# A change to a kernel

A Trainium2 kernel in raw Bass for eight cores. Each change is traced through the code before it is run; then its result is given, and at the end why.

## The inputs

From the reference program:

~~~python
kernel_name = 'mk_vit_tower_postln_d1_tok_img256_r4_b70ae5'
~~~

The reference program's inputs, by name, type and shape, before any split over the cores:

~~~text
x: float32 [128, 64, 64, 3]
L0_tok_fc0_w: float32 [3, 32]
L0_tok_fc0_b: float32 [32]
L0_tok_sw0: float32 [32, 32, 20, 20]
L0_tok_cw0: float32 [32, 32]
L0_tok_cb0: float32 [32]
L0_tok_sw1: float32 [32, 32, 20, 20]
L0_tok_cw1: float32 [32, 32]
L0_tok_cb1: float32 [32]
L0_tok_sw2: float32 [32, 32, 20, 20]
L0_tok_cw2: float32 [32, 32]
L0_tok_cb2: float32 [32]
L0_tok_sw3: float32 [32, 32, 20, 20]
L0_tok_cw3: float32 [32, 32]
L0_tok_cb3: float32 [32]
L0_tok_fc1_w: float32 [32, 64]
L0_tok_fc1_b: float32 [64]
L0_tok_fc2_w: float32 [64, 1]
L0_tok_fc2_b: float32 [1]
L0_attn_Wk: float32 [64, 64]
L0_attn_Wv: float32 [64, 64]
L0_attn_Wr: float32 [64, 64]
L0_attn_Wo: float32 [64, 64]
L0_attn_Wk_ffn: float32 [64, 256]
L0_attn_Wv_ffn: float32 [256, 64]
L0_attn_Wr_ffn: float32 [64, 64]
L0_attn_g1: float32 [64]
L0_attn_b1: float32 [64]
L0_attn_g2: float32 [64]
L0_attn_b2: float32 [64]
L0_attn_spatial_decay: float32 [64]
L0_attn_spatial_first: float32 [64]
L0_ffn_W1: float32 [64, 256]
L0_ffn_b1: float32 [256]
L0_ffn_Wg: float32 [256, 8]
L0_ffn_bg: float32 [8]
L0_ffn_Wd: float32 [8, 256, 64]
L0_ffn_bd: float32 [8, 64]
~~~

## The kernel

This version passes the check below. Parts that the changes do not touch are left out, as marked.

~~~python
from contextlib import ExitStack
import numpy as np
import concourse.bass as bass
from concourse import mybir
F32 = mybir.dt.float32
ALU = mybir.AluOpType
ACT = mybir.ActivationFunctionType
AX = mybir.AxisListType
B, HW, CH, MODES, LAYERS = 128, 64, 32, 20, 4
G = 16
CORES = B // G
PAIRS, QUADS = G // 2, G // 4
J = 4
OCTS = PAIRS // J
OCT = 2 * HW * HW
KR = 2 * MODES
HID, E = 256, 8
T64, CT = HW, HW
TOK, TILES = G * HW // 2, G * HW // 128
TAIL_W = (("ident", 128), ("wk", 128), ("wv", 128), ("wr", 128), ("wo", 128), ("wr_f", 128), ("wk_f", 2 * HID), ("w1", 2 * HID),
          ("wv_f", 2 * CT), ("wg", 2 * E), ("wd", 2 * E * CT), ("b1m", 2), ("bd", TOK), ("bg", TILES * E), ("rank", TILES * E),
          ("g1", 1), ("b1", 1), ("g2", 1), ("b2", 1), ("decay", 1), ("first", 1), ("eps", 1))
TAIL_WORDS = sum(words for name, words in TAIL_W)
NEG = -1e38
FC2_COLS = 15 + 32
FC = 128 + FC2_COLS
W_MODES = list(range(0, MODES, 2)) + list(range(1, MODES, 2))
def dft_tables():
    k, n = np.arange(MODES), np.arange(HW)
    ang = 2 * np.pi * np.outer(n, k) / HW
    cos, sin = np.cos(ang) / 8, np.sin(ang) / 8
    over_w = np.zeros((J, HW // 2, 2, 2, MODES // 2, 2, 2))
    over_h = np.zeros((2, HW, 2, 2, MODES))
    back_h = np.zeros((128, 2, 2, 4, 8))
    back_w = np.zeros((128, 2, HW))
    twice = np.where(k == 0, 1.0, 2.0)[:, None]
    for i in range(2):
        over_h[i, :, 0, 0], over_h[i, :, 0, 1] = cos, -sin
        over_h[i, :, 1, 0], over_h[i, :, 1, 1] = sin, cos
        rows = back_h[64 * i:64 * i + KR].reshape(4, 2, 5, 2, 2, 4, 8)
        c6, s6 = (a.T.reshape(4, 5, 4, 2, 8).transpose(0, 1, 3, 2, 4) for a in (cos, sin))
        rows[:, 0, :, :, 0], rows[:, 1, :, :, 0] = c6, -s6
        rows[:, 0, :, :, 1], rows[:, 1, :, :, 1] = s6, c6
        back_w[64 * i:64 * i + MODES, i], back_w[64 * i + 32:64 * i + 32 + MODES, i] = (twice * cos.T)[W_MODES], (-twice * sin.T)[W_MODES]
    for i in range(J):
        for odd in range(2):
            over_w[i, :, odd, 0, :, i // 2, i % 2], over_w[i, :, odd, 1, :, i // 2, i % 2] = cos[:32, odd::2], -sin[:32, odd::2]
    return {"t_over_w": over_w.reshape(128, J * KR), "t_over_h": over_h.reshape(128, 2 * KR),
            "t_back_h": back_h.reshape(128, 128),
            "t_back_w": back_w.reshape(128, 128),
            "t_quads": np.repeat(np.eye(4), CH, axis=0), "t_ones": (np.arange(128) % CH == 24).astype(float).reshape(128, 1)}
def build(nc, t, out):
    with ExitStack() as ctx:
        def sem(name):
            return ctx.enter_context(nc.semaphore(name))
        MODE_WORDS = CH // 2 * KR * G + 2 * 5 * MODES * CH
        fc0_w = ctx.enter_context(nc.sbuf_tensor("fc0_parts", [128, 256], F32))[:, :]
        WORDS = 53208 - 256 - MODE_WORDS
        arena = ctx.enter_context(nc.sbuf_tensor("arena", [128, WORDS], F32))
        with nc.sbuf_tensor("modes", [128, MODE_WORDS], F32) as modes:
            pass
        parts = ctx.enter_context(nc.sbuf_tensor("parts", [128, MODE_WORDS], F32))
        ps = ctx.enter_context(nc.psum_tensor("ps", [128, 8, 512], F32))
        top = [0]
        def take(n):
            top[0] += n
            assert top[0] <= WORDS, top
            return arena[:, top[0] - n:top[0]]
        over_w, over_h, back_h, back_w = take(J * KR), take(2 * KR), take(128), take(128)
        cwb = take(129)
        cw, cb = cwb[:, 0:128], cwb[:, 128:129]
        biases = take(3)
        fc0_b, fc1_b, fc2_b = (biases[:, i:i + 1] for i in range(3))
        x = take(OCTS * OCT)
        TW = 4096
        T = [take(TW), take(TW)]
        gel = [modes[:, 1024 * i:1024 * i + 1024] for i in range(8)] + [T[0][:, 1024 * (i % 4):1024 * (i % 4) + 1024] for i in range(24)]
        XT = take(4096)
        Xt = [XT[:, 1024 * i:1024 * i + 1024] for i in range(4)] + [T[0][:, 1024 * i:1024 * i + 1024] for i in range(2)]
        Z = arena[:, top[0] - 8192:top[0]]
        Y = modes[:, 0:CH // 2 * KR * G]
        VW = MODES * CH
        V = [T[0][:, VW * g:VW * g + VW] for g in range(5)] + [Y[:, 8192 + VW * g:8192 + VW * g + VW] for g in range(3)]
        ZS = [Y[:, 0:8192], Z]
        SW = 5 * 8 * CH
        stage = take(SW)
        SF = 5 * MODES * CH
        S = modes[:, MODE_WORDS - 2 * SF:MODE_WORDS - SF]
        W = [take(8 * 128) for a in range(5)] + [T[1][:, a * 1024:(a + 1) * 1024] for a in range(4)] + [T[0][:, 2560:3584]]
        W_ALL = arena[:, top[0] - 5 * 1024:top[0]]
# ... lines 91 to 94 left out
        XQ = MODE_WORDS - SF
# ... lines 96 to 100 left out
        SLOTS = 4
# ... lines 102 to 105 left out
        NCONST = 4
# ... lines 107 to 115 left out
        staged, w_spread, a_spread = [sem(f"staged{i}") for i in range(3)], sem("w_spread"), sem("a_spread")
        mix_ps, s_sb = sem("mix_ps"), sem("s_sb")
        v_loaded, v_first = [sem(f"v_loaded{i}") for i in range(PAIRS)], sem("v_first")
        z_ps, z_dve, o_ps = sem("z_ps"), sem("z_dve"), sem("o_ps")
# ... lines 120 to 132 left out
        def bank(i):
            return ps[:, i, :]
        Y_RING, F2_PAIRS, S_RING, Z_PAIRS = (4, 5, 6, 7), (0, 2), (4, 5, 6, 7), (4, 6)
        OUT_PAIRS, LAST_PAIRS = (0, 2) * 5 + (4, 6, 0, 2, 4, 6), (0, 2) * 8
        HID_RING, EX_RING, TP_BANKS = (0, 1, 2, 4), (3, 5, 6), ((0, 7), (6, 0), (6, 0))
        WARM_FIRST = 10
        WARM = (3, 1, 11, 3, 1, 4, 1, 1)
        FC_ORDER = tuple(range(0, 16, 2)) + tuple(range(1, 16, 2)) + tuple(range(16, 32))
        FC1_PAIRS, FC2_BANK = (4, 6) * 4 + (4, 6, 2) * 8, 0
        def fc_block(n):
            return G * (n % 2) + n // 2
        def r(ap):
            return ap.bitcast(mybir.dt.float32r)
        def out_pair(l, n):
            return (LAST_PAIRS if l == LAYERS - 1 else OUT_PAIRS)[n]
        def bank8(i):
            return ps[:, i, :].rearrange("p (h w) -> p h w", h=8)
        def load_x(eng):
            for s in range(SLOTS):
                src = t["x"][s // 2, :, 2048 * (s % 2):2048 * (s % 2) + 2048].rearrange("p (q f) -> q p f", q=4)
                eng.dma_start(xq[:, 512 * s:512 * s + 512], src).then_inc(xin_loaded[s], 16)
        def x0_half(s, i, half):
            h0 = 32 * (s % 2) + 16 * half
            return x[:, s // 2 * OCT:(s // 2 + 1) * OCT].rearrange("p (h i w) -> p i h w", h=HW, i=2)[:, i, h0:h0 + 16, :]
        def x0_psum(g, half):
            b = X0_BANKS[g] + 2 * half
            return ps[:, b:b + 2, :].rearrange("p b (h w) -> p (b h) w", w=HW)
        def xcols(c, i):
            o, k = divmod(c, 8)
            return x[:, o * OCT:(o + 1) * OCT].rearrange("p (h i w) -> p i h w", h=HW, i=2)[:, i, 8 * k:8 * k + 8, :]
        ACT_SPREADS = {7: 4, 12: 6}
        POOL_SPREADS = {n: i + 1 for i, n in enumerate(n for n in range(15) if n not in ACT_SPREADS)}
        def x_rows(l, u, hh):
            return (l - 1) * 32 + 24 + 16 * (u // 2) + 8 * (hh + 1)
        FOLDS = [(u, hh) for u in range(2) for hh in range(2)] + [(u, hh) for hh in range(2) for u in (2, 3)]
        TURNS = (0, 1, 2, 3, 4, 6, 5, 7)
        DVE_FOLDS = (12, 13)
        def half_sums(eng, ops, l, q, done):
            e, odd = l * 16 + q, q % 2
            u, hh = FOLDS[q // 2]
            if q >= 6:
                eng.wait_ge(t_sb, l * 16 + 2 * TURNS.index((q - 6) // 2) + q % 2 + 1)
            else:
                eng.wait_ge(t_sb, l * 16)
            eng.wait_ge(x_ready, x_rows(l, u, hh))
            src = x[:, u // 2 * OCT:(u // 2 + 1) * OCT].rearrange(
                "p (h i v w) -> p i v h w", h=HW, i=2, v=2)[:, u % 2, :, 32 * hh:32 * hh + 32, :]
            ops.tensor_tensor(halves[e % 6].rearrange("p (h w) -> p h w", w=32), src[:, 0], src[:, 1],
                              ALU.subtract if odd else ALU.add).then_inc(done, 1)
        def spread(n, by_act=False):
            tt, a = divmod(n, 5)
            Q = 4 if tt < 2 else 2
# ... lines 185 to 194 left out
        def s_part(s, tt, a):
            return s[:, a * 640:a * 640 + 640].rearrange("p (o y) -> p o y", o=CH)[:, :, 8 * tt:min(8 * tt + 8, MODES)]
        def z_pair(n):
            return Z_PAIRS[n % 2]
        def z_turn(n):
            g, oh = divmod(n, 2)
            j0 = 4 * (g // 2 % 2) + g % 2
            dst = ZS[g // 4].rearrange("p (h j o e) -> p j o h e", h=16, j=8, e=2)
            return dst[:, j0:j0 + 3:2, 16 * oh:16 * oh + 16], ps[:, z_pair(n):z_pair(n) + 2, :]
        def load_v(eng, g, c0=0, c1=VW, loaded=None):
            for kk in range(2):
                p0 = 4 * (g // 2) + 2 * kk + g % 2
                src = S[p0:p0 + 113:16, :].rearrange("p (a f) -> p a f", a=5)[:, :, c0:c1]
                eng.dma_start(V[g][64 * kk:64 * kk + KR, c0:c1], src).then_inc(loaded or v_loaded[g], 16)
        tail_w = W_ALL[:, 0:TAIL_WORDS]
        c0, cut = 0, {}
# ... lines 211 to 214 left out
        (dev, hT, decay_t, v_sb, r_sb, top_now, carry_e, new_e, past_e, now_e,
         past_p, now_v, den, x1, hx, r2_sb, vf_sb, moe, res) = bufs[:19]
        kk, hid = x[:, 19 * TOK:23 * TOK], x[:, 23 * TOK:27 * TOK]
        o_all, q_all, p_all = (x[:, 27 * TOK + (TOK + 8) * i:27 * TOK + (TOK + 8) * i + TOK + 1] for i in range(3))
        hid_hi, hid_lo, wd_hi, wd_lo = (parts[:, i:i + n] for i, n in ((0, 2048), (2048, 2048), (4096, 1024), (5120, 1024)))
        PROD, POOL_SUMS = (E + 1) * CT, TILES - 2
        ACT_PRODUCTS = (3, 6)
# ... lines 222 to 228 left out
        def starts(ap):
            return ap.rearrange("p (q t) -> p q t", t=T64)[:, :, 0:1]
        def by_row(ap):
            return ap.rearrange("p (m h) -> p h m", h=4)
        def by_tile(ap):
            return ap.rearrange("p (h m) -> p h m", h=4)
        def part(ap, h):
            return ap[:, 128 * h:128 * h + 128]
        def products(n):
            acts = len([m for m in ACT_PRODUCTS if m <= n])
            return (prod_act, acts) if n in ACT_PRODUCTS else (prod_sb, n + 1 - acts)
        def gated_tile(n):
            return 2 * (n % 4) + n // 4
        def tail_tensor(pe):
            mm = nc.tensor.matmul
            def keep_warm(n):
                for _ in range(n):
                    mm(bank(3), cut["ident"], cut["wd"][:, 0:TOK], start=True, stop=True)
            def turn(i, src):
                for h in range(4):
                    pe.wait_ge(ln_in, 2 * i + h // 2 + 1)
                    ins = nc.tensor.transpose(part(bank(TP_BANKS[i][h // 2]), h % 2), part(src, h), cut["ident"])
                    if h % 2:
                        ins.then_inc(tp_ps, 1)
            def hidden(w, filled):
                for i in range(2):
                    for m in range(2):
                        c = HID * i + 128 * m
                        mm(bank(HID_RING[2 * i + m]), cut[w][:, c:c + 128], hT, start=True, stop=True).then_inc(filled, 1)
            pe.wait_ge(tail_loaded, 16)
            keep_warm(WARM[0])
            turn(0, dev)
            keep_warm(WARM[1])
            pe.wait_ge(hT_sb, 2)
            for b, w in ((1, "wk"), (2, "wv"), (4, "wr")):
                mm(bank(b), cut[w], hT, start=True, stop=True).then_inc(kvr_ps, 1)
            keep_warm(WARM[2])
            pe.wait_ge(y_in, 1)
            for h in range(4):
                mm(part(bank(5), h), by_row(past_p)[:, h], cut["wo"], start=True, stop=True).then_inc(wo_ps, 1)
            keep_warm(WARM[3])
            turn(1, dev)
            keep_warm(WARM[4])
            pe.wait_ge(hT_sb, 4)
            hidden("wk_f", kf_ps)
            for h in range(4):
                mm(part(bank(7), h), part(hT, h), cut["wr_f"], start=True, stop=True).then_inc(r2_ps, 1)
            for i in range(2):
                pe.wait_ge(kk_sb, 2 * i + 2)
                for h in range(4):
                    for m in range(2):
                        c = 64 * (2 * h + i)
                        f = TOK * (2 * i + m)
                        ins = mm(bank(5)[:, c:c + 64], part(kk[:, f:f + TOK], h), cut["wv_f"][:, 64 * m:64 * m + 64],
                                 start=m == 0, stop=m == 1)
            ins.then_inc(vf_ps, 1)
            keep_warm(WARM[5])
            turn(2, dev)
            keep_warm(WARM[6])
            pe.wait_ge(hT_sb, 6)
            hidden("w1", w1_ps)
            keep_warm(WARM[7])
            for i in range(2):
                pe.wait_ge(hid_sb, 2 * i + 2)
                for h in range(4):
                    for m in range(2):
                        k, f = 2 * h + i, TOK * (2 * i + m)
                        ins = mm(bank(7)[:, E * k:E * k + E], part(hid[:, f:f + TOK], h), cut["wg"][:, E * m:E * m + E],
                                 start=m == 0, stop=m == 1)
            ins.then_inc(lg_ps, 1)
            pe.wait_ge(wd_split, 4)
            for n in range(TILES):
# ... lines 301 to 305 left out
                for m in range(2):
                    f, w = TOK * (2 * i + m), slice(TOK * m, TOK * m + TOK)
                    hi, lo = (r(part(a[:, f:f + TOK], h)) for a in (hid_hi, hid_lo))
                    mm(o, hi, r(wd_hi[:, w]), start=m == 0, stop=False)
                    mm(o, hi, r(wd_lo[:, w]), start=False, stop=False)
                    ins = mm(o, lo, r(wd_hi[:, w]), start=False, stop=m == 1)
                ins.then_inc(ex_ps, 1)
                if n == 1:
                    pe.wait_ge(gates_in, 1)
                    nc.tensor.transpose(bank(0)[0:64, 0:128], gate, cut["ident"]).then_inc(gT_ps, 1)
                    mm(bank(1), cut["ident"], dev, start=True, stop=False)
                    pe.wait_ge(gT_sb, 1)
                    mm(bank(1), gT[0:64, :], cut["bd"][0:64, :], start=False, stop=True).then_inc(bd_ps, 1)
        def tail_scalar(act):
            tables = [0]
            def table(f):
                nc.scalar.activation(spare[:, tables[0]:tables[0] + 1], cut["eps"], f)
                tables[0] += 1
            def norm(i):
                act.wait_ge(var_in, i + 1)
                nc.scalar.activation(rstd, mv.rearrange("p (k s) -> p k s", s=2)[:, :, 1], ACT.Sqrt,
                                     bias=cut["eps"]).then_inc(std_in, 1)
            def turned(i, dst, gain=1.0, bias=0.0):
                for k in range(2):
                    act.wait_ge(tp_ps, 2 * i + k + 1)
                    src = bank(TP_BANKS[i][k])[:, 0:256].rearrange("p (h m) -> p h m", h=2)
                    nc.scalar.activation(dst[:, 2 * k:2 * k + 2], src, ACT.Identity, scale=gain, bias=bias).then_inc(hT_sb, 1)
# ... lines 333 to 350 left out
            for f in range(4):
                act.wait_ge(kf_ps, f + 1)
                nc.scalar.activation(kk[:, TOK * f:TOK * f + TOK], bank(HID_RING[f]), ACT.Relu).then_inc(relu_sb, 1)
            act.wait_ge(r2_ps, 4)
            nc.scalar.activation(r2_sb, bank(7), ACT.Sigmoid).then_inc(sig_sb, 1)
# ... lines 356 to 379 left out
        def tail_gpsimd(pool):
            pool.wait_ge(tail_loaded, 16)
            pool.wait_ge(ht_sb, 1)
            for m in range(2):
                w = slice(TOK * m, TOK * m + TOK)
                nc.gpsimd.tensor_tensor(r(wd_hi[:, w]), cut["wd"][:, w], zero.to_broadcast([128, TOK]),
                                        ALU.add).then_inc(wd_split, 1)
# ... lines 387 to 408 left out
        def tail_vector(dve):
            steps, norms = [0], [0]
            def step(ins):
                steps[0] += 1
                ins.then_inc(dve_step, 1)
                dve.wait_ge(dve_step, steps[0])
            tt, stt = nc.vector.tensor_tensor, nc.vector.scalar_tensor_tensor
            reduce = nc.vector.tensor_reduce
            def tile(ap, k):
                return ap[:, CT * k:CT * k + CT]
            def moments(src, k):
                return nc.vector.bn_stats(bn[:, 6 * k:6 * k + 6], tile(src, k))
            def aggregate(k):
                return nc.vector.bn_aggr(mv[:, 2 * k:2 * k + 2], bn[:, 6 * k:6 * k + 6])
            def tiles(ap):
                return ap.rearrange("p (k c) -> p k c", c=CT)
            def normalise(src, dst, done):
                norms[0] += 1
                dve.wait_ge(var_in, norms[0])
                means = mv.rearrange("p (k s) -> p k s", s=2)[:, :, 0:1]
                tt(tiles(dst), tiles(src), means.to_broadcast([128, TILES, CT]), ALU.subtract).then_inc(centred, 1)
                dve.wait_ge(std_in, norms[0])
                step(nc.vector.reciprocal(rstd, rstd))
                dve.wait_ge(centred, norms[0])
                for i in range(2):
                    half, k = dst[:, TOK // 2 * i:TOK // 2 * (i + 1)], slice(TILES // 2 * i, TILES // 2 * (i + 1))
                    scale = rstd[:, k].rearrange("p (k o) -> p k o", o=1).to_broadcast([128, TILES // 2, CT])
                    tt(tiles(half), tiles(half), scale, ALU.mult).then_inc(done, 1)
            def layer_norm(src, dst, done):
                for k in range(TILES):
                    ins = moments(src, k)
                step(ins)
                for k in range(TILES):
                    ins = aggregate(k)
                ins.then_inc(var_in, 1)
                normalise(src, dst, done)
# ... lines 445 to 482 left out
            for f in range(4):
                dve.wait_ge(relu_sb, f + 1)
                k = kk[:, TOK * f:TOK * f + TOK]
                tt(k, k, k, ALU.mult).then_inc(kk_sb, 1)
            dve.wait_ge(vf_ps, 1)
# ... lines 488 to 492 left out
            for f in range(4):
                c = slice(TOK * f, TOK * f + TOK)
                dve.wait_ge(hid_sb, f + 1)
                step(nc.vector.tensor_copy(r(hid_hi[:, c]), hid[:, c]))
                tt(r(hid_lo[:, c]), hid[:, c], hid_hi[:, c], ALU.subtract).then_inc(hid_lo_sb, 1)
            def te(ap):
                return ap.rearrange("p (k e) -> p k e", e=E)
            def over_e(ap):
                return ap.rearrange("p (k o) -> p k o", o=1).to_broadcast([128, TILES, E])
# ... lines 502 to 514 left out
            def product(n):
                k = gated_tile(n)
                dve.wait_ge(ex_ps, n + 1)
                tt(prod[k][:, CT:PROD].rearrange("p (e c) -> p e c", e=E), bank(EX_RING[n % 3]).rearrange("p (e c) -> p e c", e=E),
                   gate[:, E * k:E * k + E].rearrange("p (e o) -> p e o", o=1).to_broadcast([128, E, CT]),
                   ALU.mult).then_inc(prod_sb, 1)
            def expert_sum(n):
                k = gated_tile(n)
                dve.wait_ge(bd_sb, 1)
                if n < POOL_SUMS:
                    dve.wait_ge(summed, n + 1)
                else:
                    dve.wait_ge(*products(n))
                m = 1 + (E // 2 if n < POOL_SUMS else E)
                step(reduce(tile(moe, k), prod[k][:, 0:CT * m].rearrange("p (e c) -> p c e", e=m), AX.X, ALU.add))
                step(moments(moe, k))
                return aggregate(k)
            product(0)
            dve.wait_ge(gT_ps, 1)
            nc.vector.tensor_copy(gT[0:64, :], bank(0)[0:64, 0:128]).then_inc(gT_sb, 1)
            product(1)
            for n in range(2, TILES):
                if n not in ACT_PRODUCTS:
                    product(n)
                expert_sum(n - 2)
            expert_sum(TILES - 2)
            expert_sum(TILES - 1).then_inc(var_in, 1)
            normalise(moe, res, out_ready)
        @block.gpsimd
        def _(pool):
            pool.dma_start(biases, t["fc_b"]).then_inc(biases_loaded, 16)
            pool.dma_start(quads, t["t_quads"]).then_inc(quads_loaded, 16)
            nc.gpsimd.memset(zero, 0.0).then_inc(gated, 1)
            pool.wait_ge(gated, 1)
            def fold(l, quarters):
                for q in quarters:
                    half_sums(pool, nc.gpsimd, l, q, halves_sb)
            pool.wait_ge(quads_loaded, 16)
            pool.wait_ge(staged[0], 16)
            for n in range(5):
                spread(n)
            for l in range(LAYERS):
                pool.wait_ge(staged[1], l * 16 + 16)
                pool.wait_ge(y_ps, l * 32 + 32)
                for n in (5, 6, 8, 9):
                    spread(n)
                pool.wait_ge(staged[2], l * 16 + 16)
                for n in (10, 11, 13, 14):
                    pool.wait_ge(mix_ps, l * 15 + n - 9)
                    spread(n)
                if l + 1 < LAYERS:
                    pool.wait_ge(staged[0], l * 16 + 32)
                    for n in range(5):
                        spread(n)
                    pool.wait_ge(v_first, 32 * (l + 1))
                    for g in range(PAIRS):
                        pool.wait_ge(v_loaded[g], 32 * (l + 1))
                    fold(l + 1, [q for q in range(16) if q not in DVE_FOLDS])
            tail_gpsimd(pool)
        @block.sync
        def _(sp):
            load_x(sp)
            for dst, name in ((over_w, "t_over_w"), (over_h, "t_over_h"),
                              (back_h, "t_back_h"), (back_w, "t_back_w")):
                sp.dma_start(dst, t[name]).then_inc(consts, 16)
            sp.dma_start(stage, t["sw"][0, 0:128]).then_inc(staged[0], 16)
            sp.wait_ge(w_spread, 5)
            sp.dma_start(stage, t["sw"][0, 128:256]).then_inc(staged[1], 16)
            for l in range(LAYERS):
                if l:
                    sp.wait_ge(x_ready, l * 32 + 24)
                sp.dma_start(cwb, t["cwb"][l]).then_inc(layer_w, 16)
                sp.wait_ge(w_spread, l * 13 + 9)
                sp.wait_ge(a_spread, l * 6 + 4)
                sp.dma_start(stage[0:64, :], t["sw"][l, 256:320]).then_inc(staged[2], 16)
                sp.wait_ge(s_sb, l * 15 + 15)
                load_v(sp, 0, 0, VW // 2, v_first)
                load_v(sp, 0, VW // 2, VW)
                for g in range(2, PAIRS):
                    load_v(sp, g)
                sp.wait_ge(w_spread, l * 13 + 13)
                if l + 1 < LAYERS:
                    sp.wait_ge(a_spread, l * 6 + 6)
                    sp.dma_start(stage, t["sw"][l + 1, 0:128]).then_inc(staged[0], 16)
                    sp.wait_ge(w_spread, l * 13 + 18)
                    sp.dma_start(stage, t["sw"][l + 1, 128:256]).then_inc(staged[1], 16)
            sp.wait_ge(mix_ps, LAYERS * 15)
            sp.dma_start(tail_w, t["tail_w"]).then_inc(tail_loaded, 16)
            sp.wait_ge(v_first, 32 * LAYERS)
            for g in range(PAIRS):
                sp.wait_ge(v_loaded[g], 32 * LAYERS)
            sp.dma_start(fc_raw, t["fc_w"]).then_inc(fc_loaded, 16)
            for i in range(2):
                sp.dma_start(fc2_w[1][64 * i:64 * i + 64, :], t["fc_w"][64 - 64 * i:128 - 64 * i, 128:FC]).then_inc(fc_loaded, 16)
            for i in range(2):
                c = slice(TOK // 2 * i, TOK // 2 * (i + 1))
                sp.wait_ge(out_ready, i + 1)
                sp.dma_start(out[:, c], res[:, c]).then_inc(stored, 16)
            sp.wait_ge(stored, 32)
        @block.tensor
        def _(pe):
            mm = nc.tensor.matmul
            pe.wait_ge(idle_ready, 1)
            for n in range(WARM_FIRST):
                mm(bank(1), idle[:, 0:128], idle, start=True, stop=True)
            pe.wait_ge(fc0_negated, 1)
            def fold0(g):
                s, i = FOLD0[g]
                pe.wait_ge(xq_ready, s + 1)
                for odd in range(2):
                    for v in range(2):
                        for q in range(4):
                            rows = slice(32 * q, 32 * q + 32)
                            o = bank(FOLD0_BANKS[g] + q)[:, 256 * odd:256 * odd + 256].rearrange("p (h w) -> p h w", w=32)
                            w = (fc0_n if odd and v else fc0_w)[rows, 128 * i:128 * i + 128]
                            src = xq[rows, 512 * s:512 * s + 512].rearrange("p (h v w) -> p v h w", v=2, w=32)[:, v]
                            m = mm(o, w, src, start=v == 0, stop=v == 1)
                m.then_inc(fold0_ps, 1)
            def x0(g):
                s, i = X0_ORDER[g]
                for q in range(4):
                    rows = slice(32 * q, 32 * q + 32)
                    m = mm(bank(X0_BANKS[g] + q), fc0_w[rows, 128 * i:128 * i + 128], xq[rows, 512 * s:512 * s + 512],
                           start=True, stop=True)
                m.then_inc(x0_ps, 1)
            def fc1(k):
                if k == 4:
                    pe.wait_ge(x_ready, 144)
                if k == 5:
                    pe.wait_ge(x_ready, 152)
                if k:
                    pe.wait_ge(g_sb, 2 * k if k < 5 else 2 * k - 1)
                for j in range(4):
                    for e in (2 * k, 2 * k + 1):
                        rows, a, c0 = slice(32 * j, 32 * j + 32), (j + e) % 2, 512 * fc_block(FC_ORDER[e])
                        ins = mm(bank(FC1_PAIRS[e] + j // 2)[64 * a:64 * a + 64, :], fc1_w[rows, 64 * (j % 2):64 * (j % 2) + 64],
                                 x[rows, c0:c0 + 512], start=True, stop=True)
                ins.then_inc(fc1_ps, 1)
            def fc2(b):
                for half in range(2):
                    for v in (2 * b, 2 * b + 1):
                        e, q = FC_ORDER.index(v), 2 * half + v % 2
                        ins = mm(bank(FC2_BANK)[32 * q:32 * q + 32, :], fc2_w[e % 2][:, 15 - b:47 - b],
                                 gel[e][:, 512 * half:512 * half + 512], start=b == 0, stop=b == G - 1)
                ins.then_inc(fc2_ps, 1)
            fold0(0)
            fold0(1)
            for g in range(2, 5):
                pe.wait_ge(t_sb, 2 * g - 2)
                fold0(g)
            for l in range(LAYERS):
                pe.wait_ge(consts, 16 * NCONST)
                for u in range(4):
                    if l == 0 and u == 2:
                        pe.wait_ge(t_sb, 10)
                        fold0(5)
                        pe.wait_ge(y_sb, 16)
                        fold0(6)
                        pe.wait_ge(t_sb, 12)
                        fold0(7)
                    pe.wait_ge(t_sb, l * 16 + 4 * (u + 1) if l else (8, 8, 14, 16)[u])
                    for k in range(8):
                        n = 8 * u + k
                        if l and n in (0, 2):
                            pe.wait_ge(x_ready, l * 32 + 22 + n)
                        if n >= 4:
                            pe.wait_ge(y_sb, l * 32 + n - 3)
                        for c in range(2):
                            o = bank(Y_RING[n % 4])[:, 160 * c:160 * c + 160].rearrange("p (x v m) -> p x v m", x=2, v=2)
                            for odd in range(2):
                                for p in range(0, 128, 64):
                                    c0 = odd * 2048 + (2 * k + c) * 128
                                    m = mm(o[p:p + 64, :, odd], T[u % 2][:, c0 + p // 64:c0 + 128:2], over_w[:, 80 * odd:80 * odd + 80],
                                           start=True, stop=True)
                        m.then_inc(y_ps, 1)
                for n in range(6):
                    tt, k2 = divmod(n, 2)
                    if n == 0:
                        pe.wait_ge(y_sb, l * 32 + 32)
                        if l:
                            pe.wait_ge(x_ready, l * 32 + 24)
                    if l == 0 and n in (1, 2, 3, 4):
                        if n > 1:
                            pe.wait_ge(x_ready, 4 * (n - 1))
                        x0(n - 1)
                    if n >= 2:
                        pe.wait_ge(xt_sb, l * 6 + n - 1)
                    for out_ri in range(2):
                        for ri in range(2):
                            for q in range(4 if tt < 2 else 2):
                                for e in range(2):
                                    rows, t0, c0 = slice(64 * e, 64 * e + 64), MODES * (2 * ri + out_ri), (MODES * ri + 8 * tt + 2 * q + k2) * 256
                                    m = mm(bank(F2_PAIRS[n % 2] + e)[32 * q:32 * q + MODES, 256 * out_ri:256 * out_ri + 256],
                                           over_h[rows, t0:t0 + MODES], Y[rows, c0:c0 + 256], start=ri == 0, stop=ri == 1)
                    m.then_inc(f2_ps, 1)
                for n in range(15):
                    tt, a = divmod(n, 5)
                    P = 128 if tt < 2 else 64
                    pe.wait_ge(xt_sb, l * 6 + 2 * tt + 2)
                    if n in ACT_SPREADS:
                        pe.wait_ge(a_spread, l * 6 + ACT_SPREADS[n])
                    else:
                        pe.wait_ge(w_spread, l * 13 + POOL_SPREADS[n])
                    if l == 0 and n == 0:
                        pe.wait_ge(x_ready, 16)
                    if n >= 4:
                        pe.wait_ge(s_sb, l * 15 + n - 3)
                    for b in range(4):
                        for k2 in range(2):
                            c0 = (5 * b + a) // 2 * 64 + (5 * b + a) % 2
                            lhsT = Xt[2 * tt + k2][0:P, c0:c0 + 63:2]
                            o = bank(S_RING[n % 4])[32 * b:32 * b + 32, 0:2 * P].rearrange("p (q k o) -> p q k o", k=2, o=CH)
                            c1 = (2 * b + k2) * 128
                            m = mm(o[:, :, k2], lhsT, W[n % 10][0:P, c1:c1 + P], start=True, stop=True)
                    m.then_inc(mix_ps, 1)
                def back_over_h(n):
                    g, oh = divmod(n, 2)
                    if n == 0:
                        pe.wait_ge(v_first, 32 * (l + 1))
                    else:
                        pe.wait_ge(v_loaded[g], 32 * (l + 1))
                    if n >= 2:
                        pe.wait_ge(z_dve, l * 16 + n - 1)
                    for kk in range(2):
                        rows = slice(64 * kk, 64 * kk + KR)
                        o = bank(z_pair(n) + (kk ^ g // 2 % 2)).rearrange("p (o m) -> p o m", o=16)[:, :, 0:MODES]
                        m = mm(o, back_h[rows, :], V[g][rows, VW // 2 * oh:VW // 2 * oh + VW // 2], start=True, stop=True)
                    m.then_inc(z_ps, 1)
                def channels(m):
                    if m and (m < 5 or l == LAYERS - 1):
                        pe.wait_ge(x_ready, l * 32 + 24 + 4 * m)
                    elif m:
                        pe.wait_ge(x_ready, l * 32 + 24 + 4 * m - 4)
                    for g in range(2):
                        for i in range(2):
                            for a in range(2):
                                rows, cols = (slice(64 * b, 64 * b + 64) for b in (a, a ^ i))
                                ins = mm(bank8(out_pair(l, 2 * m + i) + g)[cols], cw[rows, rows],
                                         xcols(2 * m + g, i)[rows], start=True, stop=False)
                    ins.then_inc(c_ps, 1)
                def finish(n):
                    o, k, i = n // 8, n // 2 % 4, n % 2
                    pe.wait_ge(z_dve, l * 16 + 8 * o + 4 * i + 4)
                    pe.wait_ge(c_ps, l * 8 + n // 2 + 1)
                    for h in range(8):
                        for a in range(2):
                            z0 = (4 * k + h // 2) * 512 + (4 * i + 2 * a) * 64 + h % 2
                            for g in range(2):
                                q, cols = slice(64 * g, 64 * g + 64), slice(64 * a, 64 * a + 64)
                                m = mm(bank(out_pair(l, n) + g)[cols, 64 * h:64 * h + 64],
                                       ZS[o][q, z0:z0 + 127:2], back_w[q, q], start=False, stop=h == 7)
                    m.then_inc(o_ps, 2)
                if l == 0:
                    x0(4)
                    pe.wait_ge(s_sb, 15)
                    x0(5)
                    for g in (6, 7):
                        pe.wait_ge(x_ready, 2 * g + 6)
                        pe.wait_ge(x0_dve, g - 5)
                        x0(g)
                    pe.wait_ge(x_ready, 24)
                    pe.wait_ge(x0_dve, 4)
                pe.wait_ge(layer_w, l * 16 + 16)
                channels(0)
                for n in range(6):
                    back_over_h(n)
                finish(0)
                back_over_h(6)
                back_over_h(7)
                finish(1)
                for n in range(1, 8):
                    if n < 5:
                        back_over_h(6 + 2 * n)
                        back_over_h(7 + 2 * n)
                    elif l == LAYERS - 1:
                        if n == 5:
                            pe.wait_ge(fc_loaded, 48)
                        fc1(n - 5)
                    channels(n)
                    finish(2 * n)
                    finish(2 * n + 1)
            fc1(3)
            fc1(4)
            for k in range(5, 16):
                fc1(k)
                pe.wait_ge(g_sb, 2 * k)
                for b in (2 * k - 10, 2 * k - 9) if k < 9 else (k - 1,):
                    fc2(b)
            pe.wait_ge(g_sb, 2 * G)
            fc2(G - 1)
            tail_tensor(pe)
        @block.scalar
        def _(act):
            act.dma_start(fc0_raw, t["fc0_w"]).then_inc(fc0_loaded, 16)
            act.dma_start(ones, t["t_ones"]).then_inc(ones_loaded, 16)
            act.wait_ge(fcb_zeroed, 1)
            for i in range(2):
                act.dma_start(fc0_n[24:121:32, 128 * i:128 * i + 128],
                              t["fc_b"][:, 0:1].rearrange("p o -> o p").to_broadcast([4, 128]),
                              allow_slow_non_contiguous=True).then_inc(fc0_loaded, 16)
            act.wait_ge(ones_loaded, 16)
            for s in range(SLOTS):
                act.wait_ge(xin_loaded[s], 16)
                c = slice(512 * s, 512 * s + 512)
                nc.scalar.activation(xq[:, c], xq[:, c], ACT.Identity, bias=ones).then_inc(xq_ready, 1)
            act.wait_ge(biases_loaded, 16)
            def x0(g, half):
                act.wait_ge(x0_ps, g + 1)
                nc.scalar.activation(x0_half(*X0_ORDER[g], half), x0_psum(g, half), ACT.Identity).then_inc(x_ready, 2)
            for l in range(LAYERS):
                act.wait_ge(consts, 16 * NCONST)
                if l:
                    act.wait_ge(w_spread, l * 13)
                for n in range(32):
                    u, k = divmod(n, 8)
                    act.wait_ge(y_ps, l * 32 + n + 1)
                    dst = Y.rearrange("p (k c i) -> p c k i", c=CH // 2, i=G)
                    src = bank(Y_RING[n % 4])[:, 0:320].rearrange("p (c k i) -> p c k i", c=2, i=J)
                    nc.scalar.activation(dst[:, 2 * k:2 * k + 2, :, 4 * u:4 * u + 4], src, ACT.Identity).then_inc(y_sb, 1)
                if l == 0:
                    for g in range(4):
                        x0(g, 0)
                        x0(g, 1)
                act.wait_ge(quads_loaded, 16)
                act.wait_ge(staged[1], l * 16 + 16)
                spread(7, by_act=True)
                act.wait_ge(staged[2], l * 16 + 16)
                act.wait_ge(mix_ps, l * 15 + 3)
                spread(12, by_act=True)
                act.wait_ge(s_sb, l * 15 + 15)
                load_v(act, 1)
                if l == 0:
                    for g in range(4, 8):
                        x0(g, 0)
                act.wait_ge(layer_w, l * 16 + 16)
                def fc_gelu(e):
                    act.wait_ge(fc1_ps, e // 2 + 1)
                    if e >= 12:
                        act.wait_ge(fc2_ps, FC_ORDER[e - 4] // 2 + 1)
                    pair = ps[:, FC1_PAIRS[e]:FC1_PAIRS[e] + 2, :].rearrange("p b f -> p (b f)")
                    nc.scalar.activation(gel[e], pair, ACT.Gelu, bias=fc1_b).then_inc(g_sb, 1)
                for n in range(16):
                    act.wait_ge(o_ps, l * 32 + 2 * n + 2)
                    b = out_pair(l, n)
                    dst = x[:, 2048 * (n // 2):2048 * (n // 2) + 2048].rearrange("p (h i w) -> p i h w", i=2, w=HW)[:, n % 2]
                    src = ps[:, b:b + 2, :].rearrange("p g (h w) -> p (g h) w", w=HW)
                    nc.scalar.activation(dst, src, ACT.Gelu, bias=cb).then_inc(x_ready, 2)
                    if l == LAYERS - 1 and n in (9, 11, 13, 15):
                        fc_gelu(n - 9)
                        fc_gelu(n - 8)
            for e in range(8, 2 * G):
                fc_gelu(e)
            tail_scalar(act)
        @block.vector
        def _(dve):
            nc.vector.memset(idle, 0.0).then_inc(idle_ready, 1)
            nc.vector.memset(fc0_n, 0.0).then_inc(fcb_zeroed, 1)
            dve.wait_ge(fc0_loaded, 48)
            nc.vector.tensor_tensor(fc0_w, fc0_raw, fc0_n, ALU.add).then_inc(fc0_summed, 1)
            dve.wait_ge(fc0_summed, 1)
            nc.vector.tensor_scalar(fc0_n, fc0_w, -1.0, None, ALU.mult).then_inc(fc0_negated, 1)
            def turn0(g):
                s, i = FOLD0[g]
                dve.wait_ge(fold0_ps, g + 1)
                for odd in range(2):
                    src = ps[:, FOLD0_BANKS[g]:FOLD0_BANKS[g] + 4, 256 * odd:256 * odd + 256]
                    dst = T[i][:, 2048 * odd:2048 * odd + 2048].rearrange(
                        "p (c h e) -> p h c e", h=HW, e=2)[:, 32 * (s % 2):32 * (s % 2) + 32]
                    nc.vector.transpose(dst, src).then_inc(t_sb, 1)
            def turn(l, u, quarter):
                hh, odd = divmod(quarter, 2)
                q = 2 * FOLDS.index((u, hh)) + odd
                e = l * 16 + q
                if q in DVE_FOLDS:
                    dve.wait_ge(halves_dve, (l - 1) * 2 + q - 11)
                else:
                    dve.wait_ge(halves_sb, (l - 1) * 14 + (q if q < 12 else q - 2) + 1)
                src = halves[e % 6].rearrange("p (h w) -> p h w", w=32)
                dst = T[u % 2][:, 2048 * odd:2048 * odd + 2048].rearrange(
                    "p (c h e) -> p h c e", h=HW, e=2)[:, 32 * hh:32 * hh + 32]
                nc.vector.transpose(dst, src).then_inc(t_sb, 1)
            for g in range(8):
                if g in (4, 6):
                    dve.wait_ge(y_ps, 8 if g == 4 else 16)
                turn0(g)
            for l in range(LAYERS):
                for u in range(1, 4) if l else ():
                    if u == 1:
                        dve.wait_ge(o_ps, (l - 1) * 32 + 24)
                    if u >= 2:
                        if u == 2:
                            for q in DVE_FOLDS:
                                half_sums(dve, nc.vector, l, q, halves_dve)
                        dve.wait_ge(y_ps, l * 32 + 8 * (u - 1))
                    for quarter in range(4):
                        turn(l, u, quarter)
                for n in range(6):
                    M = 128 if n < 4 else 64
                    dve.wait_ge(f2_ps, l * 6 + n + 1)
                    b = F2_PAIRS[n % 2]
                    src = ps[0:M, b:b + 2, :].rearrange("p e (r c i) -> p r i c e", r=2, c=CH // 2)
                    dst = Xt[n][0:M].rearrange("p (h r i e) -> p r i h e", r=2, i=G, e=2)
                    for ri in range(2):
                        m = nc.vector.transpose(dst[:, ri], src[:, ri])
                    m.then_inc(xt_sb, 1)
                for n in range(15):
                    tt, a = divmod(n, 5)
                    w = 256 if tt < 2 else 128
                    dve.wait_ge(mix_ps, l * 15 + n + 1)
                    src = bank(S_RING[n % 4])[:, 0:w].rearrange("p (y o) -> p o y", o=CH)
                    nc.vector.tensor_copy(s_part(S, tt, a), src).then_inc(s_sb, 1)
                if l == 0:
                    for g in range(4, 8):
                        dve.wait_ge(x0_ps, g + 1)
                        nc.vector.tensor_copy(x0_half(*X0_ORDER[g], 1), x0_psum(g, 1)).then_inc(x0_dve, 1)
                dve.wait_ge(w_spread, l * 13 + 13)
                dve.wait_ge(a_spread, l * 6 + 6)
                for n in range(16):
                    dve.wait_ge(z_ps, l * 16 + n + 1)
                    dst, src = z_turn(n)
                    nc.vector.transpose(dst, src).then_inc(z_dve, 1)
                if l + 1 < LAYERS:
                    for quarter in range(4):
                        turn(l + 1, 0, quarter)
            dve.wait_ge(fc2_ps, G)
            nc.vector.tensor_scalar(ht, bank(FC2_BANK), fc2_b, None, ALU.add).then_inc(ht_sb, 1)
            dve.wait_ge(ht_sb, 1)
            tail_vector(dve)
def twice(a):
    n = a.shape[1]
    d = np.zeros((128, 2 * n), a.dtype)
    d[:64, :n], d[64:, n:] = a, a
    return d
def tail_weights(a):
    A, F = "L0_attn_", "L0_ffn_"
    halves = lambda w: w.reshape(2, 128, -1).transpose(1, 0, 2).reshape(128, -1)
    column = lambda v: np.tile(v, 2).reshape(128, 1)
    bd = np.zeros((128, TOK), a[F + "bd"].dtype)
    for k in range(TILES):
        bd[E * k:E * k + E, CT * k:CT * k + CT] = a[F + "bd"]
    w = {"ident": np.eye(128, dtype=np.float32), "wk": twice(a[A + "Wk"]), "wv": twice(a[A + "Wv"]), "wr": twice(a[A + "Wr"]),
         "wo": twice(a[A + "Wo"]), "wr_f": twice(a[A + "Wr_ffn"]), "wk_f": twice(a[A + "Wk_ffn"]),
         "w1": twice(a[F + "W1"]), "wv_f": halves(a[A + "Wv_ffn"]), "wg": halves(a[F + "Wg"]),
         "wd": halves(a[F + "Wd"].transpose(1, 0, 2)), "b1m": a[F + "b1"].reshape(2, 128).T, "bd": bd,
         "bg": np.tile(a[F + "bg"], (128, TILES)),
         "rank": np.tile(np.arange(E, 0, -1).astype(np.float32), (128, TILES)),
         "g1": column(a[A + "g1"]), "b1": column(a[A + "b1"]), "g2": column(a[A + "g2"]), "b2": column(a[A + "b2"]),
         "decay": column(a[A + "spatial_decay"]), "first": column(a[A + "spatial_first"]),
         "eps": np.full((128, 1), 1e-5, np.float32)}
    return np.concatenate([w[name] for name, words in TAIL_W], axis=1)
def laid_out(inputs):
    a = {k: np.asarray(v) for k, v in inputs.items()}
    x = a["x"].reshape(CORES, OCTS, J, 2, HW * HW, 3).transpose(0, 1, 3, 2, 5, 4).reshape(CORES, OCTS, 24, HW * HW)
    d = {}
    d["sw"] = np.stack([a[f"L0_tok_sw{l}"][..., W_MODES].reshape(CH, CH, 4, 5, 10, 2).transpose(4, 0, 3, 2, 5, 1).reshape(
        10 * CH, 5 * 8 * CH) for l in range(LAYERS)])
    F = a["x"].dtype
    d["fc0_w"] = np.zeros((128, 256), F)
    for q, i, j in np.ndindex(4, 2, J):
        row, col = 32 * q + 12 * i + 3 * j, 128 * i + CH * j
        d["fc0_w"][row:row + 3, col:col + CH] = a["L0_tok_fc0_w"]
    d["cwb"] = np.zeros((LAYERS, 128, 129), F)
    for l in range(LAYERS):
        for j in range(J):
            q = slice(CH * j, CH * j + CH)
            d["cwb"][l, q, q], d["cwb"][l, q, 128] = a[f"L0_tok_cw{l}"].T, a[f"L0_tok_cb{l}"]
    w1, w2 = a["L0_tok_fc1_w"], a["L0_tok_fc2_w"].reshape(64)
# ... lines 982 to 987 left out
    d["fc_b"] = np.stack([np.tile(a["L0_tok_fc0_b"], 4), np.tile(a["L0_tok_fc1_b"], 2),
# ... lines 989 to 994 left out
def kernel(**inputs):
    import concourse.bacc as bacc
    from concourse.bass_utils import run_bass_kernel_spmd
    nc = bacc.Bacc("TRN2", target_bir_lowering=False, num_devices=1)
    in_maps = laid_out(inputs)
    t = {k: nc.dram_tensor(k, v.shape, F32, kind="ExternalInput").ap() for k, v in in_maps[0].items()}
    out = nc.dram_tensor("out", (128, TOK), F32, kind="ExternalOutput").ap()
    build(nc, t, out)
    r = run_bass_kernel_spmd(nc, in_maps, core_ids=list(range(CORES)))
    h = np.stack([r.results[c]["out"] for c in range(CORES)])
    return h.reshape(CORES, 2, OCTS, 2, 16, 4, 2, CT).transpose(0, 2, 1, 3, 6, 4, 5, 7).reshape(B, HW, CT)
~~~

## The check

Each version is built for the chip and then run in the instruction-level simulator with its race detector on. The run must end, and the outputs must be finite and agree with the reference within bounds. A version can fail by a data race, a semaphore race, a deadlock, NaN or inf, wrong values, a read of memory that it has not written, or a refusal by the build. The simulator fills memory that was never written with NaN and refuses most reads of bytes that still belong to an earlier tile.

## Change 1, to the kernel above

~~~diff
--- before.py
+++ after.py
@@ -727,6 +727,9 @@
                             c1 = (2 * b + k2) * 128
                             m = mm(o[:, :, k2], lhsT, W[n % 10][0:P, c1:c1 + P], start=True, stop=True)
                     m.then_inc(mix_ps, 1)
+                def keep_warm(times):
+                    for _ in range(times):
+                        mm(bank(7), cw, x[:, OCTS * OCT - 512:], start=True, stop=True)
                 def back_over_h(n):
                     g, oh = divmod(n, 2)
                     if n == 0:
@@ -735,6 +738,11 @@
                         pe.wait_ge(v_loaded[g], 32 * (l + 1))
                     if n >= 2:
                         pe.wait_ge(z_dve, l * 16 + n - 1)
+                    if 0 < n < 8:
+                        for kk in range(2):
+                            rows = slice(64 * kk, 64 * kk + KR)
+                            o = bank(z_pair(n) + kk).rearrange("p (o m) -> p o m", o=16)[:, :, MODES:32]
+                            mm(o, back_h[rows, :], x[rows, OCTS * OCT - 192:], start=True, stop=True)
                     for kk in range(2):
                         rows = slice(64 * kk, 64 * kk + KR)
                         o = bank(z_pair(n) + (kk ^ g // 2 % 2)).rearrange("p (o m) -> p o m", o=16)[:, :, 0:MODES]
@@ -776,6 +784,8 @@
                     pe.wait_ge(x0_dve, 4)
                 pe.wait_ge(layer_w, l * 16 + 16)
                 channels(0)
+                pe.wait_ge(s_sb, l * 15 + 12)
+                keep_warm(3)
                 for n in range(6):
                     back_over_h(n)
                 finish(0)
~~~

### Trace

1. Hunks in order:
   - Hunk 1 defines `keep_warm(times)`: full-array matmuls into bank 7, reading `cw` and the last 512 columns of `x`.
   - Hunk 2 adds, in `back_over_h(n)` for n = 1..7, two matmuls into `bank(z_pair(n) + kk)`, columns `MODES:32` of each group. Stationary is `back_h[rows]`, moving is the last 192 columns of `x`.
   - Hunk 3 adds, after `channels(0)`, a wait `s_sb >= l*15+12` and `keep_warm(3)`.

2. Is bank 7 free at `keep_warm`? `S_RING[n % 4]` gives bank 7 to n = 3, 7, 11. DVE's copy for n = 11 brings `s_sb` to l*15+12, which is the added wait. Copies n = 12, 13, 14 use banks 4, 5, 6. In layer 0, `x0` banks are named in `X0_BANKS`, which is left out, but `x_ready >= 24` (16 from g 0..3, 8 from g 4..7 half 0) and `x0_dve >= 4` cover all their readers. `channels(0)` uses pairs 0 and 2, banks 0..3. Bank 7 has no open reader.

3. Can the new wait block? All 15 `mix_ps` increments come from earlier PE matmuls, and DVE copies follow them without needing anything later from PE. It is met.

4. Are `cw` and `x` written? `layer_w >= l*16+16` stands before `channels(0)`. The tail of `x` is h = 60..63 of octet 1. In layer 0 the two waits of step 2 cover it. For l > 0, PE waited `x_ready >= l*32+24`, the total after layer l-1 (24 + 32 per layer). The next writer is the Gelu of n = 14, 15, behind `o_ps` increments from later PE matmuls, and matmuls complete in order. Next layer's `cwb` load waits for `x_ready` at (l+1)*32+24. Both operands are safe.

5. Shapes: bank 512 as o=16 gives m=32; `MODES:32` is 12, so 16*12 = 192 outputs against 192 moving columns. K = 40 on both operands at partitions 0 or 64; fp32 throughout. M = 128. Legal on the printed lines.

6. What do columns 20..31 do downstream? DVE transposes the whole pair, so they land on rows 20..31 of each 32-block of `ZS`. `back_w` fills rows 64i..+20 and 64i+32..+20 only, leaving zeros there. `x` and `back_h` are finite, so the product adds 0. The real matmul's `start=True` clears only bits, and neither group accumulates. Values stay right if the writes land.

7. DVE versus the added writes: n = 1 follows `v_first` and `v_loaded[0]`, whose loads waited `s_sb` l*15+15, so banks 6 and 7 are free. For n >= 2, `z_dve >= l*16+n-1` means transpose n-2, same pair, is done. `z_ps` rides on the last real matmul. Nothing open against DVE.

8. TensorE against itself: does any bank receive two row tiles? The added matmul kk=0 reads rows 0..39, kk=1 rows 64..103: two different row tiles. Real ones go to `z_pair(n) + (kk ^ g // 2 % 2)`.
   - n = 1 (g=0): added 0→6, 1→7; real 0→6, 1→7. Same tile per bank.
   - n = 2, 3 (g=1): g//2%2 = 0, again matching.
   - n = 4 (g=2): g//2%2 = 1. Added: rows 0→bank 4, rows 64→bank 5. Real: rows 0→bank 5, rows 64→bank 4.
   - n = 7 (g=3): added rows 0→6, rows 64→7; real rows 0→7, rows 64→6.

   So for n = 4..7 the added kk=1 matmul (rows 64, bank z+1) is directly followed by real kk=0 (rows 0, bank z+1), both over all 128 output partitions. No wait lies between: the `z_dve` wait precedes both.

9. Does queue order suffice? The Trainium skill's PSUM page says two TensorE writes from different row tiles of one tiling mode into one bank × quadrant raise the collision error, with software left to synchronise them; tiles in disjoint row groups run concurrently. Disjoint columns do not help. 192 columns is well over the 4 at which the error was measured.

10. Does the existing code avoid this? Within one old `back_over_h`, each bank has one row tile. `channels` crosses tiles only into different column halves. `finish` does meet a bank quadrant written by the other row tile, and there PE waits on its own `c_ps`: an explicit ordering that has no other reader. The new pairs at n = 4..7 have no counterpart.

11. Weighing: `keep_warm`, operands, values and waits close. The fault is the missing exchange of banks for g = 2, 3, first met at n = 4 of layer 0 and certain in program text. Whether the detector counts column-disjoint writes of one bank is the remaining doubt. The forecast is an unordered PSUM bank conflict.

Verdict before the run: it fails with a data race (chance of passing: 30 in 100).

### Result

The version failed with a data race.

~~~text
PsumBankConflict: PSUM bank conflict (core 0): PE WRITE(ps) and the earlier PE WRITE(ps) both use PSUM bank 5, partitions 0-31, and nothing orders them: the earlier instruction is PE instruction #733 and engine PE is only synchronized with PE instructions through #727. PSUM collision: two Tensor Engine matmuls from different row tiles (stationary operands at SBUF partitions 64 and 0, tiling mode 64x128) write the same PSUM bank quadrant (partitions 0-127 and 0-127) without ordering. The PE array runs different row tiles of one tiling mode concurrently; on trn2 this is NRT error 1004 (PSUM_COLLISION) at 4 or more fp32 columns per matmul and silently wrong sums at 1-2 columns.
Prior Instruction I-1314 :  PE Matmult out=[dt.float32@ps_set+2580:[[4096, 128], [32, 16], [1, 12]]] in=[dt.float32@arena_set+2340788:[[36312, 40], [1, 192]], dt.float32@arena_set+2324208:[[36312, 40], [1, 128]]] start_tensor_calc=True stop_tensor_calc=True tile_size=(64, 128) tile_position=(64, 0) 
Current Instruction I-1315 :  PE Matmult out=[dt.float32@ps_set+2560:[[4096, 128], [32, 16], [1, 20]]] in=[dt.float32@arena_set+18292:[[36312, 40], [1, 320]], dt.float32@arena_set+240:[[36312, 40], [1, 128]]] start_tensor_calc=True stop_tensor_calc=True tile_size=(64, 128) tile_position=(0, 0) 
~~~

## Trying a fix

Step 8 found this fault: the first write, at 2580 = 5*512 + 20 with rows 64, is the added `kk` = 1 matmul of n = 4; the second, at 2560 with rows 0, is the real `kk` = 0. The added bank needs the same exchange by `g // 2 % 2`.

~~~diff
--- before.py
+++ after.py
@@ -742,5 +742,5 @@
                         for kk in range(2):
                             rows = slice(64 * kk, 64 * kk + KR)
-                            o = bank(z_pair(n) + kk).rearrange("p (o m) -> p o m", o=16)[:, :, MODES:32]
+                            o = bank(z_pair(n) + (kk ^ g // 2 % 2)).rearrange("p (o m) -> p o m", o=16)[:, :, MODES:32]
                             mm(o, back_h[rows, :], x[rows, OCTS * OCT - 192:], start=True, stop=True)
                     for kk in range(2):
~~~

For every n from 1 to 7 an added matmul and the real one in its bank now use the same rows. Between n - 2 and n in one pair, the `z_dve` wait follows `z_ps` on the last real matmul, so the tile may change there. Counts and space stay the same. The spare columns still meet zero rows of `back_w`. A remaining risk is a later conflict hidden by this one, which looks small. Chance of passing: 90 in 100.

The patched version passed the check.

The run confirms that the exchanged bank satisfies the detector and that the added columns leave the values within bounds; the patched version was not run on a chip. The patch cures the fault: each call keeps one row tile per bank, with no added wait. It gives up nothing of the change, and the printed code shows no other place to mend. The forecast's worry about a later hidden conflict did not come true.

## Why change 1 failed

The rule that decides comes from the message and the Trainium skill's PSUM page: two row tiles of one tiling mode may not write one PSUM bank quadrant unordered, and queue order does not order them. Before the change one row tile per bank held within a call, and the `z_dve` wait separated calls on one pair. A chip would be harmed: the page gives error 1004 at 4 or more fp32 columns.

The trace in hindsight. The forecast was right, and by the real cause. Step 8 decided it, by tabulating banks against row tiles, and it holds.

The doubt left in step 11, whether the detector counts writes to disjoint columns of one bank, is settled: columns 20 to 31 against 0 to 19 of each group are reported. The patched version keeps `keep_warm(3)`, the wait on `s_sb` and the extra columns, which agrees with steps 2 to 7 in the simulator. Step 2 leaned on `X0_BANKS`, which is left out, and said so. No second fault showed.

To carry over. When extra matmuls that use only some row groups of the array are added beside existing ones, tabulate bank and quadrant against the stationary operand's start partition for every trip, any XOR exchange included: two different row tiles of one tiling mode may not write one bank quadrant without a wait or an explicit drain that orders them, even at disjoint columns.
